# A change to a kernel

A Trainium2 kernel in raw Bass. Each change is traced through the code before it is run; then its result is given, and at the end why.

## The inputs

From the reference program:

~~~python
kernel_name = 'mk_gnn_ffn_d1_gnn_r32_c3d6ba'
~~~

The reference program's inputs, by name, type and shape:

~~~text
x: float32 [3125, 256]
src: int32 [53125]
dst: int32 [53125]
edge_attr_64: float32 [53125, 64]
node_vec1: float32 [3125, 1]
L0_gnn_W_self: float32 [256, 256]
L0_gnn_W_func: float32 [256, 256]
L0_gnn_W_att: float32 [1, 576]
L0_ffn_router_w: float32 [8, 256]
L0_ffn_w1: float32 [8, 682, 256]
L0_ffn_w2: float32 [8, 256, 682]
L0_ffn_w3: float32 [8, 682, 256]
~~~

## The kernel

This version passes the check below. Parts that the changes do not touch are left out, as marked.

~~~python
from contextlib import ExitStack
import concourse.bass as bass
from concourse import mybir
P = 128
N, C, EDGES, EF = 3125, 256, 53125, 64
E, H = 8, 682
TILES = -(-N // P)
NP = TILES * P
G = 512
KG = G // P
LOADS = 8
GROUPS = -(-EDGES // (LOADS * G)) * LOADS
RING = 4
PAIRS = GROUPS * TILES
PAD_DST = TILES * P
AHEAD = 12
BATCH = 4
# ... lines 18 to 20 left out
SETTLED = 12
# ... lines 22 to 29 left out
PART_LOADS = [(a // W_GROUPS, b // W_GROUPS) for a, b in PARTS]
# ... lines 31 to 33 left out
ZR = C + 2
TR = C + E
X_SLOTS = TILES * C // (KG * ZR)
KC = C // P
HC = [(a, min(P, H - a)) for a in range(0, H, P)]
NH = len(HC)
# ... lines 40 to 43 left out
HPAD = NH * P
W1_AT, W3_AT, W2_AT = 0, KC * H, 2 * KC * H
WE = W2_AT + NH * C
RAW = 3
PIECES = ((0, 2 * WE // 3), (2 * WE // 3, WE))
CHUNKS = [(i * WE // 8, (i + 1) * WE // 8) for i in range(8)]
SLOTS = (2 * N + E * (P - 1)) // P
DUMP = NP
# ... lines 52 to 56 left out
EXPERTS_AFTER = (44,)
PEEL = GROUPS // AHEAD
# ... lines 59 to 65 stand in the diff
assert GROUPS <= P and PAIRS % LOADS == 0 and AHEAD % BATCH == 0 and GROUPS % BATCH == 0
# ... lines 67 to 73 stand in the diff
    ttab = nc.dram_tensor("ttab", [NP, TR], fp32, kind="Internal").ap()
    with ExitStack() as ctx:
        def sb(name, shape, dt=fp32):
            return ctx.enter_context(nc.sbuf_tensor(name, shape, dt))
        def sem(name):
            return ctx.enter_context(nc.semaphore(name))
# ... lines 80 to 84 left out
        acc = sb("acc", [P, (TILES + 1) * ZR])
        late = sb("late", [P, LATE])
        ident = sb("ident", [P, P])
        iota_row = sb("iota_row", [P, P])
        before = sb("before", [P, P])
# ... lines 90 to 97 left out
        node_id = sb("node_id", [P, TILES])
        valid = sb("valid", [P, TILES])
        thr = sb("thr", [P, TILES])
        scal = sb("scal", [P, TILES * 3])
        den_col = sb("den_col", [P, TILES])
        eps = sb("eps", [P, 1])
# ... lines 104 to 106 left out
        logits = sb("logits", [P, TILES * E])
        first_of = sb("first_of", [1, 2, GROUPS], i32)
        flag = sb("flag", [1, 1], i32)
        split_next = sb("split_next", [1, SLOTS], i32)
        expert_of = sb("expert_of", [1, SLOTS], i32)
# ... lines 112 to 122 stand in the diff
            if len(shape) == 2:
                v = v.rearrange("p (a b) -> p a b", b=shape[1])
            return v, at + words
# ... lines 126 to 207 left out
        e_lo, o = carve(Wf, o, [2, G])
        prob_n, o = carve(Wf, o, [2, G])
# ... lines 210 to 230 stand in the diff
        exp_cmp, o = carve(acc, o, [SLOTS, E - 1])
# ... lines 232 to 244 stand in the diff
        y_out, o = carve(late, o, [2, C])
        y_part, o = carve(late, o, [C])
        assert o <= LATE
        o = behind
        ex, o = carve(late, o, [TILES, E])
        probs, o = carve(late, o, [TILES, E])
# ... lines 251 to 258 stand in the diff
        cum_ex, o = carve(late, o, [E, TILES])
        slot, o = carve(late, o, [E, TILES])
        tmp_ej, o = carve(late, o, [E, TILES])
        t25, o = carve(late, o, [6, TILES])
# ... lines 263 to 268 left out
        hidT_lo = operands[:, 4 * C + NH * P:4 * C + 2 * NH * P]
        split_pairs = split_w[:, :].rearrange("p (b w) -> p b w", w=WE)
        scal_by_tile = scal[:, :].rearrange("p (t c) -> p t c", c=3)
        xg_flat = xg[:, :, :].rearrange("p a b -> p (a b)")
# ... lines 273 to 279 stand in the diff
        att_padded = sem("att_padded")
        w_copied = sem("w_copied")
# ... lines 282 to 313 left out
        stream_over = sem("stream_over")
# ... lines 315 to 323 left out
        x2_ready = sem("x2_ready")
# ... lines 325 to 339 left out
        gates_stored = sem("gates_stored")
        choice_ready = sem("choice_ready")
# ... lines 342 to 348 stand in the diff
        lo_split = [sem(f"lo_split{p}") for p in range(2)]
        finish_over = sem("finish_over")
# ... lines 351 to 367 left out
        passed = {str(eng.engine): sem(f"passed{n}") for n, eng in enumerate((nc.vector, nc.gpsimd))}
        with ExitStack() as way:
# ... lines 370 to 390 left out
            sums_psum = way_sem("sums_psum")
            sums_added = way_sem("sums_added")
            next_added = way_sem("next_added")
            run_marks_in = [way_sem(f"run_marks_in{k}") for k in range(AHEAD // BATCH)]
        with ExitStack() as way:
# ... lines 396 to 414 left out
            sum_psum = way_sem("sum_psum")
# ... lines 416 to 452 left out
        def raw(e, piece):
            a, b = PIECES[piece]
            return Wf[:, bass.ds((e % RAW) * WE + a, b - a)]
        def split(e, part, piece):
            a, b = PIECES[piece]
            return split_w[:, bass.ds((e % 2) * (2 * WE) + (part * WE + a), b - a)]
        def split_hi(eng, e):
            for piece in range(2):
                nc.scalar.activation(split(e, 0, piece), raw(e, piece), ACT.Copy).then_inc(hi_split, 1)
        def split_lo(eng, v, e, piece):
            eng.wait_ge(hi_split, 2 * e + (1 + piece))
            if not isinstance(e, int):
                eng.wait_ge(lo_split[piece], e)
                held(eng)
            elif e > 0:
# ... lines 468 to 473 stand in the diff
            e = eng.value_load(split_next[0:1, bass.ds(t, 1)], min_val=0, max_val=E - 1)
# ... lines 475 to 477 left out
        def once(eng, value):
            return value if isinstance(value, int) else eng.snap(value)
# ... lines 480 to 490 left out
        def tiled(stage):
            def at_group(t, k, r):
                j = r * NODE_RING + k // BATCH
                if k % BATCH or (isinstance(j, int) and j >= TILES):
                    return
                stage(j, k // BATCH, r)
            return at_group
# ... lines 498 to 504 left out
        def _(sp):
# ... lines 506 to 564 left out
            def in_order():
# ... lines 566 to 581 left out
                def marks_load(t, k, r):
# ... lines 583 to 585 left out
                    slot = k // BATCH
                    if at_least(t, AHEAD):
                        sp.wait_ge(runs_ready, b - AHEAD // BATCH + 1)
                    for i, (of, lo) in enumerate(((0, 0), (0, 1), (1, 2), (1, 1))):
                        sp.dma_start(run_marks[slot][0:BC, i * P:(i + 1) * P],
# ... lines 591 to 597 stand in the diff
                later_vectors(W_LOADS)
# ... lines 599 to 609 left out
                def loaded(n, k, r):
                    sp.wait_ge(src_dst_loaded[k], 32 * (r + 1))
                    sp.sem_inc(dst_here_now, 1)
                run(sp, PAIRS, LOADS, 2, [(0, load), (2, loaded)])
                sp.wait_ge(stream_over, 1)
                run(sp, TILES, NODE_RING, TILES // NODE_RING, [(0, node_load)])
# ... lines 616 to 628 stand in the diff
            for e in range(RAW, E):
                for piece in range(2):
                    sp.wait_ge(lo_split[piece], e + 1 - RAW)
                for n, (a, b) in enumerate(CHUNKS):
                    sp.dma_start(W[:, e % RAW, a:b], experts[e, :, a:b]).then_inc(experts_in[e % RAW], 16)
                    sp.wait_ge(experts_in[e % RAW], 16 * (1 + len(CHUNKS) * (e // RAW - 1) + n + 1))
                sp.sem_inc(raw_in, 1)
            sp.wait_ge(dump_stored, 16)
            sp.wait_ge(y_added, 16 * SLOTS)
        @block.gpsimd
        def _(pool):
# ... lines 640 to 645 left out
            nc.gpsimd.affine_select(out=ident[:, :], in_=ident[:, :], compare_op=ALU.not_equal, fill=1.0,
                                    base=0, pattern=[[-1, P]], channel_multiplier=1).then_inc(pool_consts, 1)
            nc.gpsimd.affine_select(out=before[:, :], in_=before[:, :], compare_op=ALU.is_gt, fill=0.0,
                                    base=0, pattern=[[1, P]], channel_multiplier=-1).then_inc(pool_consts, 1)
            nc.gpsimd.affine_select(out=mirror[:, :], in_=mirror[:, :], compare_op=ALU.not_equal, fill=1.0,
                                    base=1 - P, pattern=[[1, P]], channel_multiplier=1).then_inc(pool_consts, 1)
            nc.gpsimd.iota(io_i, pattern=[[1, P]], base=0, channel_multiplier=0).then_inc(pool_consts, 1)
# ... lines 653 to 673 left out
            def general():
                pool.wait_ge(edge_score_ready, len(PARTS))
                def gather(n, k, r):
                    if at_least(n, LOADS):
                        pool.wait_ge(sum_psum, n - LOADS + 1)
# ... lines 679 to 685 left out
                def add_s1(n, k, r):
                    pool.wait_ge(load_gathered[k], 16 * KG * (r + 1))
                    nc.gpsimd.tensor_tensor(q[:, k * KG:(k + 1) * KG], edge_score[:, cols(group(n), KG)],
# ... lines 689 to 704 stand in the diff
                    pool.wait_ge(y_added, 16 * t)
                nc.gpsimd.indirect_dma_start(
                    out=out, out_offset=bass.IndirectOffsetOnAxis(ap=slot_rows[:, 2 * t + 1:2 * t + 2], axis=0),
                    in_=y_out[:, k % 2, :], in_offset=None, compute_op=ALU.add).then_inc(y_added, 16)
            def gather_rows(t, k, r):
                if at_least(t, RING):
                    pool.wait_ge(y_ready, t - RING + 1)
                nc.gpsimd.indirect_dma_start(
                    out=xg[:, k, :], out_offset=None, in_=ttab,
                    in_offset=bass.IndirectOffsetOnAxis(ap=slot_rows[:, 2 * t:2 * t + 1], axis=0))\
                    .then_inc(row_gathered[k], 16)
            def lo_piece(t, k, r):
# ... lines 717 to 722 stand in the diff
        @block.scalar
        def _(act):
            act.wait_ge(eps_ready, 1)
            def root(t):
                act.wait_ge(stats_ready, t + 1)
                nc.scalar.activation(std[:, t:t + 1], mv2a[:, t, 1:2], ACT.Sqrt, bias=eps[:, 0:1]).then_inc(std_ready, 1)
# ... lines 729 to 733 left out
            def s_copy(n):
                a, m = BLOCKS[n]
                act.wait_ge(s1_psum, n + 1)
                two = ps[5 + n % 2][:, 0:m // P * 2].rearrange("p (t two) -> p two t", two=2)
                nc.scalar.activation(scal_by_tile[:, a // P:(a + m) // P, 0], two[:, 1, :], ACT.Copy).then_inc(z_ready, 1)
                nc.scalar.activation(rows[:, a // P:(a + m) // P, C], two[:, 0, :], ACT.Copy).then_inc(z_ready, 1)
            def s2_copy(n):
                a, m = BLOCKS[n]
                act.wait_ge(s2_psum, n + 1)
                nc.scalar.activation(s2_row[:, a:a + m], ps[2 + n % 2][:, 0:m], ACT.Copy).then_inc(s2_spread, 1)
# ... lines 744 to 794 left out
            def hn2T_copy(j, k, r):
# ... lines 796 to 799 left out
            def x2_store(j, k, r):
                act.wait_ge(x2_ready, j + 1)
                act.dma_start(out[cols(j, P), :], x2[:, k, :]).then_inc(both_stored[k], 16)
            def hn2_store(j, k, r):
                act.wait_ge(hn2_ready, j + 1)
                act.dma_start(ttab[cols(j, P), 0:C], hn[:, k, :]).then_inc(both_stored[k], 16)
            def in_order():
                def later_scores(t, k, r):
# ... lines 808 to 810 left out
                def back_copy(t, k, r):
# ... lines 812 to 816 left out
                    nc.scalar.activation(back_sb, ps[4][:, 0:2 * BC], ACT.Copy).then_inc(back_ready, 1)
                def exps(t, k, r):
# ... lines 819 to 821 left out
                    nc.scalar.activation(prob[:, k * KG:k * KG + BC], below, ACT.Exp).then_inc(prob_ready, 1)
# ... lines 823 to 828 stand in the diff
                                                    bias=dst_at[:, cols(t * KG + c, 1)], scale=-1.0)
                    last.then_inc(dist_ready, 1)
                def spread(t, k, r):
                    act.wait_ge(neg_ready, batch(k, r) + 1)
                    act.wait_ge(dist_ready, t + 1)
                    if at_least(t, 3):
                        act.wait_ge(sums_psum, t - 2)
                    for c in range(BY_ACT):
                        at = k * KG + c
                        last = nc.scalar.activation(prob_hot[:, k % 3, c * P:(c + 1) * P], dist[:, k % 2, c * P:(c + 1) * P],
                                                    ACT.Relu, bias=prob[:, at:at + 1], scale=prob_neg[:, at:at + 1])
                    last.then_inc(hot_prob, 1)
                run(act, GROUPS, AHEAD, PEEL, [(7, exps), (7, spread), (6, back_copy), (6, distance), (0, later_scores),
# ... lines 842 to 848 stand in the diff
                def q_copy(s, k, r):
# ... lines 850 to 852 left out
                    nc.scalar.activation(q_step[:, k, :], q[:, cols(s % LOADS, KG)], ACT.Copy).then_inc(q_ready, 1)
                def exps(s, k, r):
# ... lines 855 to 864 left out
                    nc.scalar.activation(corr[:, k:k + 1], bias[:, b, 2:3], ACT.Exp).then_inc(exps_done, 1)
                def probT_copy(s, k, r):
                    act.wait_ge(probT_psum, s + 1)
                    if at_least(s, 2):
                        act.wait_ge(sum_psum, s - 1)
                    nc.scalar.activation(probT[:, k % 2, :], ps[2 + k % 2][:, 0:G], ACT.Copy)\
                        .then_inc(probT_ready, 1)
# ... lines 872 to 884 stand in the diff
                    act.wait_ge(raw_in, e + 1)
                    split_hi(act, e)
# ... lines 887 to 898 left out
            def hidT_copy(t, k, r):
# ... lines 900 to 902 left out
                nc.scalar.activation(hidT_hi[:, 0:4 * P], ps[6][:, 0:4 * P], ACT.Copy).then_inc(hidT_hi_ready, 1)
                nc.scalar.activation(hidT_hi[:, 4 * P:6 * P], ps[7][:, 0:2 * P], ACT.Copy).then_inc(hidT_hi_ready, 1)
# ... lines 905 to 911 left out
        def _(pe):
            mm, tr = nc.tensor.matmul, nc.tensor.transpose
# ... lines 914 to 929 left out
            def s_of(t):
# ... lines 931 to 934 left out
                at = 2 * (t - n * KG)
# ... lines 936 to 962 left out
            def scores_of(n):
                part = [b > n for a, b in PART_LOADS].index(True)
# ... lines 965 to 1013 left out
            def in_order():
                def later_scores(t, k, r):
# ... lines 1016 to 1020 left out
                def score_rows_of(t, k, r):
                    if k % BATCH:
                        return
                    at = k * KG
# ... lines 1025 to 1067 left out
            def general():
# ... lines 1069 to 1087 left out
                def weighted(s, k, r):
                    b = k % 2
                    at = once(pe, (s % LOADS) * (KG * ZR))
# ... lines 1091 to 1096 left out
                    last.then_inc(sum_psum, 1)
# ... lines 1098 to 1100 left out
            pe.wait_ge(choice_ready, 1)
            pe.wait_ge(pool_consts, 3)
# ... lines 1103 to 1112 stand in the diff
                return pe.value_load(expert_of[0:1, bass.ds(t, 1)], min_val=0, max_val=E - 1)
            def tokens_T(t, k, r):
# ... lines 1115 to 1118 left out
            def up(e, k, lo, n, banks):
                at = once(pe, (e % 2) * (2 * WE) + lo)
# ... lines 1121 to 1128 left out
            tile_expert = []
            def up_first(t, k, r):
# ... lines 1131 to 1138 stand in the diff
            def up_second(t, k, r):
                e = tile_expert.pop()
# ... lines 1141 to 1143 left out
            def hidden_T(t, k, r):
# ... lines 1145 to 1147 left out
                    pe.wait_ge(hidT_lo_ready, t)
                for i, (a, n) in enumerate(HC):
# ... lines 1150 to 1156 stand in the diff
                def high(i):
                    return mm(ps[5][:, 0:2 * C].rearrange("p (b c) -> p b c", c=C), hidT_hi[:, i * P:(i + 1) * P],
                              split_pairs[:, bass.ds(two, 2), W2_AT + i * C:W2_AT + (i + 1) * C],
                              start=(i == 0), stop=(i == NH - 1))
# ... lines 1161 to 1166 left out
                high(NH - 1).then_inc(y_psum, 1)
            run(pe, SLOTS, RING, 1, [(1, up_first), (2, hidden_T), (0, tokens_T), (1, up_second), (2, down)])
        @block.vector
        def _(dve):
            v = nc.vector
            count = [0]
            def link(ins):
                count[0] += 1
                ins.then_inc(chain, 1)
                dve.wait_ge(chain, count[0])
            v.memset(eps[:, :], EPS).then_inc(eps_ready, 1)
# ... lines 1178 to 1228 left out
            v.tensor_reduce(bad[:, 4:5], bad[:, 0:4], AX.X, ALU.max).then_inc(bad_ready, 1)
# ... lines 1230 to 1233 left out
            v.tensor_scalar(flag[0:1, :], ps[7][0:1, 0:1], 0.0, None, ALU.is_gt).then_inc(way_ready, 1)
# ... lines 1235 to 1244 left out
            for i in range(2):
                link(v.tensor_tensor(row_marks[0:GROUPS, i, :], row_int[0:GROUPS, 2 * i, :], row_int[0:GROUPS, 2 * i + 1, :],
                                     ALU.not_equal))
# ... lines 1248 to 1253 stand in the diff
                dve.wait_ge(w_back, part + 1)
                v.tensor_copy(edge_score[:, a * KG:b * KG].rearrange("p (g c) -> p c g", c=KG),
                              ps[1][:, 0:(b - a) * KG].rearrange("p (c g) -> p c g", c=KG)).then_inc(edge_score_ready, 1)
                dve.wait_ge(edge_score_ready, part + 1)
# ... lines 1258 to 1265 left out
            def x_plus_hn(j, k, r):
                dve.wait_ge(x_loaded[k], 48 * (r + 1))
                v.tensor_tensor(x_hn[:, k, :], x_in[:, k, :], hn_in[:, k, :], ALU.add).then_inc(xhn_ready, 1)
            def where_edge(j, k, r):
                dve.wait_ge(hs_psum, j + 1)
                dve.wait_ge(idle_ready, j + 1)
                v.scalar_tensor_tensor(idle[:, k, :], ps[6][:, 0:C], has_edge[:, cols(j, 1)], idle[:, k, :],
                                       ALU.mult, ALU.add).then_inc(or_idle, 1)
# ... lines 1274 to 1298 left out
            def in_order():
                near = iota_row[:, 0:WIN].unsqueeze(1).to_broadcast([P, KG, WIN])
                at_window = []
                def later_scores(t, k, r):
# ... lines 1303 to 1353 left out
                def spread_rest(t, k, r):
                    dve.wait_ge(prob_ready, batch(k, r) + 1)
                    if at_least(t, 3):
                        dve.wait_ge(sums_psum, t - 2)
                    for c in range(BY_ACT, KG):
                        at = k * KG + c
# ... lines 1360 to 1368 left out
                def add_sums(t, k, r):
# ... lines 1370 to 1372 left out
                    at = tile_at(dve, t - 1)
                    dve.wait_ge(sums_psum, t + 1)
                    if isinstance(t, int) and t == 1:
                        dve.wait_ge(ones_set, 2)
                    if at_least(u, 1):
                        dve.wait_ge(sums_added, u)
                        dve.wait_ge(next_added, u)
# ... lines 1380 to 1385 stand in the diff
                        pairs = min(pairs, GROUPS // 2)
                    dve.wait_ge(sums_added, pairs)
                    dve.wait_ge(next_added, pairs)
                    den_of(j, k, r)
                run(dve, GROUPS, AHEAD, PEEL, [(5, runs), (7, largest), (0, plus_s1), (7, shifted_down), (9, add_sums),
                                               (0, s2_at), (SETTLED + 9, tiled(settled_den)),
                                               (SETTLED + 14, tiled(where_edge)), (0, s2_sum),
                                               (SETTLED + 13, tiled(x_plus_hn)), (SETTLED + 14, tiled(residual)),
# ... lines 1394 to 1400 stand in the diff
                    scores_kept(part)
                dve.wait_ge(ones_set, 2)
                v.memset(scal_by_tile[:, :, 2], NO_MAX).then_inc(scal_set, 1)
                v.tensor_scalar(scal_by_tile[:, :, 1], scal_by_tile[:, :, 0], SLOPE, None, ALU.mult).then_inc(scal_set, 1)
                dve.wait_ge(scal_set, 2)
                def mask_of(s, k, r):
                    dve.wait_ge(dst_here_now, s + 1)
                    v.tensor_scalar(mask[:, k % 2, :], dst_in[:, cols(s % LOADS, G)], node(s),
                                    MASKED, ALU.not_equal, ALU.mult).then_inc(masked, 1)
# ... lines 1410 to 1425 left out
                def new_max(s, k, r):
# ... lines 1427 to 1432 left out
                    v.tensor_scalar(bias[:, k % 2, :], terms(s), small[:, k, 3:4], None,
                                    ALU.subtract).then_inc(bias_ready, 1)
# ... lines 1435 to 1443 left out
                def add_sum(s, k, r):
                    dve.wait_ge(sum_psum, s + 1)
                    if at_least(s, 1):
                        dve.wait_ge(acc_done, s)
                    at = acc[:, cols(tile(s), ZR)]
                    v.scalar_tensor_tensor(at, at, corr[:, k:k + 1], ps[4 + k % 2][:, 0:ZR], ALU.mult, ALU.add)\
                        .then_inc(acc_done, 1)
                run(dve, PAIRS, RING, 2, [(1, largest), (2, keep_max), (0, mask_of), (1, with_s2),
                                          (SUM_LAG, add_sum), (1, leaky), (2, probs_of), (1, new_max)])
                dve.wait_ge(acc_done, PAIRS)
# ... lines 1454 to 1459 stand in the diff
            def over_e(a):
# ... lines 1461 to 1468 stand in the diff
            dve.wait_ge(exp_ready, 1)
# ... lines 1470 to 1489 stand in the diff
            link(v.reciprocal(t25[:, 5, :], t25[:, 5, :]))
            link(v.tensor_tensor(gates, probs, both, ALU.mult))
            link(v.tensor_tensor(gates, gates, over_e(t25[:, 5, :]), ALU.mult))
            v.memset(tick[:, :], 0.0).then_inc(gates_ready, 1)
# ... lines 1494 to 1565 stand in the diff
                    .then_inc(hid_a_ready, 1)
            def hid_second(t, k, r):
                dve.wait_ge(silu_b, t + 1)
                v.tensor_tensor(hid[:, k % 2, H + HALF_P - REST:H + HALF_P], s_act[:, H - REST:H], ps[3][:, HB - REST:HB],
                                ALU.mult).then_inc(hid_b_ready, 1)
                v.tensor_tensor(hid[:, k % 2, HA:H], s_act[:, HA:H], ps[3][:, 0:HB], ALU.mult)\
                    .then_inc(hid_b_ready, 1)
            def xT_low(t, k, r):
                dve.wait_ge(xT_ready, t + 1)
                at = slice((k % 2) * C, (k % 2 + 1) * C)
                v.tensor_tensor(xT_lo[:, at], ps[4][:, 0:C], xT_hi[:, at].bitcast(fp32), ALU.subtract)\
                    .then_inc(xT_lo_ready, 1)
            def hidT_low(t, k, r):
                if at_least(t, 1):
                    dve.wait_ge(y_psum, t)
                for bank, lo, hi, copied in ((ps[6], 0, 4, 1), (ps[7], 4, 5, 2)):
                    dve.wait_ge(hidT_hi_ready, 2 * t + copied)
                    at = slice(lo * P, hi * P)
# ... lines 1584 to 1654 left out
~~~

## The check

Each version is built for the chip and then run in the instruction-level simulator with its race detector on. The run must end, and the outputs must be finite and agree with the reference within bounds. A version can fail by a data race, a semaphore race, a deadlock, NaN or inf, wrong values, a read of memory that it has not written, or a refusal by the build. The simulator fills memory that was never written with NaN and refuses most reads of bytes that still belong to an earlier tile.

## Change 1, to the kernel above

~~~diff
--- before.py
+++ after.py
@@ -59,7 +59,11 @@
 SP_PEEL = GROUPS // AHEAD
 S2 = 2 * TILES
 RE = TILES * E
-LATE = max(S2 * SLOTS + H + 2 * HPAD + NH * P + 2 * C, KC * NP)
+HALF_ROWS = 2048
+BY_Q = 10
+HI_AT = (119, 122, 123)
+LOW_AT = 127
+LATE = max(S2 * SLOTS // 2 + H + 2 * HPAD + NH * P + 2 * C, KC * NP)
 EPS = 1e-5
 MASKED = -1e30
 NO_MAX = -1e26
@@ -67,7 +71,7 @@
 assert SLOTS % RING == 0 and GROUPS % 2 == 0 and SETTLED % BATCH == 0
 def build(nc, x, src, src_batch, dst, dst_by_edge, dst_ends, mark_rows, wt, w_func, w_func_t, w_self_t, att_nodes, att_edge,
           router, experts, out):
-    fp32, i32, bf16, fp32r = mybir.dt.float32, mybir.dt.int32, mybir.dt.bfloat16, mybir.dt.float32r
+    fp32, i32, fp16, fp32r = mybir.dt.float32, mybir.dt.int32, mybir.dt.float16, mybir.dt.float32r
     ALU, ACT, AX = mybir.AluOpType, mybir.ActivationFunctionType, mybir.AxisListType
     ztab = nc.dram_tensor("ztab", [NP, ZR], fp32, kind="Internal").ap()
     marks_tab = nc.dram_tensor("marks_tab", [2, QE + 2, P], fp32, kind="Internal").ap()
@@ -112,11 +116,18 @@
         slot_rows = sb("slot_rows", [P, SLOTS * 2], i32)
         xg = sb("xg", [P, RING, TR])
         tick = sb("tick", [P, 1])
+        iota_h = sb("iota_h", [P, P], fp16)
+        token_val = sb("token_val", [P, TILES])
+        no_node = sb("no_node", [P, TILES])
+        thr0 = sb("thr0", [P, TILES])
+        exp_neg = sb("exp_neg", [P, E])
+        dump_p = sb("dump_p", [P, 1])
+        exp_warm = sb("exp_warm", [P, 1])
         def carve(region, at, shape, dt=fp32):
             n = 1
             for d in shape:
                 n *= d
-            words = n if dt != bf16 else n // 2
+            words = n if dt != fp16 else n // 2
             v = region[:, at:at + words]
             if dt != fp32:
                 v = v.bitcast(dt)
@@ -210,21 +221,14 @@
         probT, o = carve(Wf, o, [2, G])
         dst_in, o = carve(Wf, o, [LOADS * G], i32)
         assert o <= RAW * WE
-        ohr, o = carve(acc, 0, [S2, P], bf16)
-        oht, o = carve(acc, o, [S2, SLOTS], bf16)
-        iota_b, o = carve(acc, o, [P], bf16)
+        ohr, o = carve(acc, 0, [S2, P], fp16)
         slots_f, o = carve(acc, o, [S2])
         slots_i, o = carve(acc, o, [S2], i32)
         st_i, o = carve(acc, o, [S2], i32)
         sr_i, o = carve(acc, o, [S2], i32)
         st_f, o = carve(acc, o, [S2])
         sr_f, o = carve(acc, o, [S2])
-        st_b, o = carve(acc, o, [S2], bf16)
-        sr_b, o = carve(acc, o, [S2], bf16)
-        tile_b, o = carve(acc, o, [S2], bf16)
-        io_slot, o = carve(acc, o, [SLOTS], i32)
-        slot_no, o = carve(acc, o, [SLOTS])
-        slot_b, o = carve(acc, o, [SLOTS], bf16)
+        below_zero, o = carve(acc, o, [SLOTS])
         tok, o = carve(acc, o, [SLOTS])
         unused, o = carve(acc, o, [SLOTS])
         row_f, o = carve(acc, o, [SLOTS])
@@ -232,13 +236,8 @@
         exp_f, o = carve(acc, o, [SLOTS])
         split_f, o = carve(acc, o, [SLOTS])
         behind_f, o = carve(acc, o, [SLOTS])
-        p_plus1, o = carve(acc, o, [1])
-        dump_p, o = carve(acc, o, [1])
-        io_p, o = carve(acc, o, [1], i32)
-        exp_neg, o = carve(acc, o, [E])
-        io_e, o = carve(acc, o, [E], i32)
         assert o <= TILES * ZR
-        moving, behind = carve(late, 0, [S2, 2 * SLOTS], bf16)
+        moving, behind = carve(late, 0, [S2, SLOTS], fp16)
         o = behind
         s_act, o = carve(late, o, [H])
         hid, o = carve(late, o, [2, HPAD])
@@ -251,8 +250,9 @@
         rest, o = carve(late, o, [TILES, E])
         eq, o = carve(late, o, [TILES, E])
         cand, o = carve(late, o, [TILES, E])
-        top0, o = carve(late, o, [TILES, E])
-        top1, o = carve(late, o, [TILES, E])
+        top_slot, o = carve(late, o, [2, TILES * E])
+        tops, o = carve(late, o, [2, TILES * E])
+        top0, top1 = (tops[:, c, :].rearrange("p (t e) -> p t e", e=E) for c in range(2))
         both, o = carve(late, o, [TILES, E])
         gates, o = carve(late, o, [TILES, E])
         cum, o = carve(late, o, [E, TILES])
@@ -273,7 +273,6 @@
         ps = [ctx.enter_context(nc.psum_tensor(f"bank{b}", [P, 512], fp32)) for b in range(8)]
         pool_consts = sem("pool_consts")
         blank = sem("blank")
-        late_ramps = sem("late_ramps")
         eps_ready = sem("eps_ready")
         vec_loaded = [sem(f"vec_loaded{k}") for k in range(W_RING)]
         vec_used = sem("vec_used")
@@ -342,7 +341,9 @@
         rank_psum = sem("rank_psum")
         onehot_ready = sem("onehot_ready")
         token_psum = sem("token_psum")
+        rows_ready = sem("rows_ready")
         slots_ready = sem("slots_ready")
+        choice_consts = sem("choice_consts")
         experts_in = [sem(f"experts_in{k}") for k in range(RAW)]
         raw_in = sem("raw_in")
         hi_split = sem("hi_split")
@@ -468,6 +469,16 @@
                 eng.wait_ge(lo_split[piece], e)
             v.tensor_tensor(split(e, 1, piece), raw(e, piece), split(e, 0, piece).bitcast(fp32), ALU.subtract)\
                 .then_inc(lo_split[piece], 1)
+        def third(part):
+            m = (PIECES[0][1] - PIECES[0][0]) // 3
+            return slice(part * m, (part + 1) * m if part < 2 else PIECES[0][1] - PIECES[0][0])
+        def first_hi_part(part):
+            last = nc.scalar.activation(split(0, 0, 0)[:, third(part)], raw(0, 0)[:, third(part)], ACT.Copy)
+            if part == 2:
+                last.then_inc(hi_split, 1)
+        def first_lo_part(v, part):
+            return v.tensor_tensor(split(0, 1, 0)[:, third(part)], raw(0, 0)[:, third(part)],
+                                   split(0, 0, 0).bitcast(fp32)[:, third(part)], ALU.subtract)
         def at_new_expert(eng, t, work):
             if isinstance(t, int) and t == 0:
                 return
@@ -591,7 +602,8 @@
                                      marks_tab[of, bass.ds(b * BC + lo, BC), :]).then_inc(run_marks_in[slot], 16)
                 run(sp, GROUPS, AHEAD, SP_PEEL, [(0, src_load), (0, vectors_later), (0, marks_load),
                                                  (SETTLED + 13, tiled(node_load))])
-                sp.wait_ge(stream_over, 1)
+                sp.wait_ge(sums_added, GROUPS // 2)
+                sp.wait_ge(next_added, GROUPS // 2)
                 for e in range(len(EXPERTS_AFTER), RAW):
                     expert_load(e)
             def general():
@@ -616,13 +628,15 @@
                 for e in range(RAW):
                     expert_load(e)
             branch(sp, in_order, general)
-            for e in range(RAW):
-                sp.wait_ge(experts_in[e], 16)
-                sp.sem_inc(raw_in, 1)
+            sp.wait_ge(experts_in[0], 16)
+            sp.sem_inc(raw_in, 1)
             sp.wait_ge(logit_ready, TILES)
             for k in range(NODE_RING):
                 sp.wait_ge(both_stored[k], 32 * uses(k))
             sp.sem_inc(finish_over, 1)
+            for e in range(1, RAW):
+                sp.wait_ge(experts_in[e], 16)
+                sp.sem_inc(raw_in, 1)
             sp.wait_ge(gates_ready, 1)
             sp.dma_start(ttab[:, C:TR].rearrange("(t p) e -> p t e", p=P), gates).then_inc(gates_stored, 16)
             sp.wait_ge(gates_stored, 16)
@@ -689,16 +703,12 @@
                                             zg[:, k * KG:(k + 1) * KG, C], ALU.add).then_inc(q_of_load, 1)
                 run(pool, PAIRS, LOADS, 2, [(0, gather), (1, add_s1)])
             branch(pool, in_order, general)
-            pool.wait_ge(x2_ready, TILES)
-            nc.gpsimd.iota(io_slot, pattern=[[1, SLOTS]], base=0, channel_multiplier=0).then_inc(late_ramps, 1)
-            nc.gpsimd.iota(io_p, pattern=[[0, 1]], base=1, channel_multiplier=1).then_inc(late_ramps, 1)
-            nc.gpsimd.iota(io_e, pattern=[[1, E]], base=-E, channel_multiplier=0).then_inc(late_ramps, 1)
             pool.wait_ge(finish_over, 1)
             pool.wait_ge(gates_stored, 16)
             pool.wait_ge(dump_stored, 16)
             for k in range(NODE_RING):
                 pool.wait_ge(both_stored[k], 32 * uses(k))
-            pool.wait_ge(slots_ready, 1)
+            pool.wait_ge(rows_ready, 1)
             def add(t, k, r):
                 pool.wait_ge(y_ready, t + 1)
                 if at_least(t, 1):
@@ -717,6 +727,7 @@
                 at_new_expert(pool, t, lambda e: split_lo(pool, nc.gpsimd, e, 1))
             def second_expert(t, k, r):
                 if isinstance(t, int) and t == RING - 1:
+                    pool.wait_ge(slots_ready, 1)
                     for piece in range(2):
                         split_lo(pool, nc.gpsimd, 1, piece)
             run(pool, SLOTS, RING, SLOTS // RING, [(0, gather_rows), (4, add), (0, second_expert), (5, lo_piece)])
@@ -823,6 +834,13 @@
                     act.wait_ge(prob_ready, batch(k, r) + 1)
                     nc.scalar.activation(prob_neg[:, k * KG:k * KG + BC], prob[:, k * KG:k * KG + BC], ACT.Copy,
                                          scale=-1.0).then_inc(neg_ready, 1)
+                def first_hi(t, k, r):
+                    for part, at in enumerate(HI_AT):
+                        if isinstance(t, int) and t == at - SETTLED - 7:
+                            if part == 0:
+                                act.wait_ge(raw_in, 1)
+                                act.wait_ge(sums_psum, GROUPS)
+                            first_hi_part(part)
                 def distance(t, k, r):
                     for c in range(BY_ACT):
                         last = nc.scalar.activation(dist[:, k % 2, c * P:(c + 1) * P], iota_row[:, :], ACT.Abs,
@@ -842,7 +860,8 @@
                                                (SETTLED + 12, tiled(aggT_copy)), (SETTLED + 10, tiled(share_of)),
                                                (SETTLED + 10, tiled(idle_of)), (SETTLED + 16, tiled(std2)),
                                                (SETTLED + 15, tiled(x2_store)), (SETTLED + 18, tiled(hn_second)),
-                                               (SETTLED + 20, tiled(hn2T_copy)), (SETTLED + 19, tiled(hn2_store))])
+                                               (SETTLED + 20, tiled(hn2T_copy)), (SETTLED + 19, tiled(hn2_store)),
+                                               (SETTLED + 7, first_hi)])
             def general():
                 for part in range(1, len(PARTS)):
                     scores_copy(part)
@@ -872,13 +891,18 @@
                 run(act, PAIRS, RING, 2, [(0, q_copy), (2, exps), (3, probT_copy)])
                 run(act, TILES, NODE_RING, TILES // NODE_RING, [(0, share_of), (1, aggT_copy), (0, idle_of), (3, std2), (3, x2_store),
                                                    (4, hn_second), (4, hn2_store), (5, hn2T_copy)])
+                act.wait_ge(raw_in, 1)
+                act.wait_ge(sum_psum, PAIRS)
+                for part in range(3):
+                    first_hi_part(part)
             branch(act, in_order, general)
+            nc.scalar.activation(exp_warm[:, :], eps[:, :], ACT.Exp)
             act.wait_ge(shifted, 1)
             nc.scalar.activation(ex, probs, ACT.Exp).then_inc(exp_ready, 1)
             act.wait_ge(finish_over, 1)
-            for e in range(2):
-                act.wait_ge(raw_in, e + 1)
-                split_hi(act, e)
+            nc.scalar.activation(split(0, 0, 1), raw(0, 1), ACT.Copy).then_inc(hi_split, 1)
+            act.wait_ge(raw_in, 2)
+            split_hi(act, 1)
             act.wait_ge(slots_ready, 1)
             def hi_parts(t, k, r):
                 def work(e):
@@ -1103,10 +1127,10 @@
             chosen = both.rearrange("p t e -> p e t")
             mm(ps[0][:, 0:RE], before[:, :], chosen, start=True, stop=True)
             mm(ps[1][:, 0:RE], ones[:, 0:P], chosen, start=True, stop=True).then_inc(rank_psum, 1)
-            pe.wait_ge(onehot_ready, 1)
             for q in range(S2):
-                last = mm(ps[2][:, 0:2 * SLOTS], ohr[:, q, :], moving[:, q, :], start=(q == 0),
-                          stop=(q == S2 - 1))
+                if q % BY_Q == 0:
+                    pe.wait_ge(onehot_ready, q // BY_Q + 1)
+                last = mm(ps[2][:, 0:SLOTS], ohr[:, q, :], moving[:, q, :], start=(q == 0), stop=(q == S2 - 1))
             last.then_inc(token_psum, 1)
             pe.wait_ge(slots_ready, 1)
             def expert(t):
@@ -1131,8 +1155,7 @@
                 e = once(pe, expert(t))
                 tile_expert.append(e)
                 pe.wait_ge(xT_lo_ready, t + 1)
-                for piece in range(2):
-                    pe.wait_ge(lo_split[piece], e + 1)
+                pe.wait_ge(lo_split[0], e + 1)
                 if at_least(t, 1):
                     pe.wait_ge(hid_a_ready, t)
                 up(e, k, 0, HA, (ps[0], ps[1])).then_inc(up_a_psum, 1)
@@ -1150,7 +1173,9 @@
                     last = tr(ps[6 + i // 4][:, (i % 4) * P:(i % 4 + 1) * P], hid[:, k % 2, a:a + P], ident[:, :])
                 last.then_inc(hidT_psum, 1)
             def down(t, k, r):
-                two = once(pe, (expert(t) % 2) * 2)
+                e = once(pe, expert(t))
+                two = once(pe, (e % 2) * 2)
+                pe.wait_ge(lo_split[1], e + 1)
                 pe.wait_ge(hidT_hi_ready, 2 * (t + 1))
                 if at_least(t, 1):
                     pe.wait_ge(y_ready, t)
@@ -1248,6 +1273,14 @@
                 v.tensor_scalar(row_marks[0:GROUPS, i, :], row_marks[0:GROUPS, i, :], MASKED, None, ALU.mult)\
                     .then_inc(row_marks_ready, 1)
             v.memset(tick[:, :], 0.0).then_inc(early_free, 1)
+            v.tensor_copy(iota_h[:, :], iota_row[:, :])
+            v.tensor_scalar(no_node[:, :], valid[:, :], -2.0 * E, 2.0 * E, ALU.mult, ALU.add)
+            v.tensor_scalar(thr0[:, :], thr[:, :], -float(P), None, ALU.add)
+            v.tensor_scalar(exp_neg[:, :], iota_row[:, 0:E], -float(E), None, ALU.add)
+            v.tensor_scalar(dump_p[:, :], node_id[:, 0:1], float(DUMP - (HALF_ROWS - 1)), None, ALU.add)
+            link(v.tensor_scalar(token_val[:, :], node_id[:, :], float(HALF_ROWS), None, ALU.is_ge))
+            link(v.scalar_tensor_tensor(token_val[:, :], node_id[:, :], -float(HALF_ROWS), token_val[:, :], ALU.add, ALU.add))
+            v.tensor_tensor(token_val[:, :], token_val[:, :], valid[:, :], ALU.mult).then_inc(choice_consts, 1)
             dve.wait_ge(s2_spread, len(BLOCKS))
             def scores_kept(part):
                 a, b = PARTS[part]
@@ -1380,6 +1413,11 @@
                     for to, of, done in ((at, here_first, sums_added), (at + ZR, here_next, next_added)):
                         v.scalar_tensor_tensor(acc[:, bass.ds(to, ZR)], ps[2 + k // 2 % 2][:, 0:ZR], of[:, cols(t - 1, 1)],
                                                acc[:, bass.ds(to, ZR)], ALU.mult, ALU.add).then_inc(done, 1)
+                def first_low(t, k, r):
+                    if isinstance(t, int) and t == LOW_AT - SETTLED - 15:
+                        dve.wait_ge(hi_split, 1)
+                        for part in range(2):
+                            first_lo_part(v, part)
                 def settled_den(j, k, r):
                     pairs = j * (BATCH // 2) + SETTLED // 2
                     if isinstance(j, int):
@@ -1394,7 +1432,7 @@
                                                (0, plus_s2), (SETTLED + 15, tiled(stats2)), (SETTLED + 17, tiled(inv_std2)),
                                                (0, leaky), (SETTLED + 15, tiled(mean_var2)),
                                                (SETTLED + 17, tiled(neg_mean2)), (SETTLED + 22, tiled(logit_copy)),
-                                               (7, spread_rest), (0, later_scores)])
+                                               (7, spread_rest), (0, later_scores), (SETTLED + 15, first_low)])
                 v.memset(tick[:, :], 0.0).then_inc(stream_over, 1)
             def general():
                 for part in range(1, len(PARTS)):
@@ -1454,6 +1492,9 @@
                 v.memset(tick[:, :], 0.0).then_inc(stream_over, 1)
                 run(dve, TILES, NODE_RING, TILES // NODE_RING, [(0, den_of), (0, x_plus_hn), (2, where_edge), (2, residual), (2, stats2),
                                                    (2, mean_var2), (3, inv_std2), (3, neg_mean2), (6, logit_copy)])
+                dve.wait_ge(hi_split, 1)
+                for part in range(2):
+                    first_lo_part(v, part)
             branch(dve, in_order, general)
             dve.wait_ge(logit_ready, TILES)
             lg = logits[:, :].rearrange("p (t e) -> p t e", e=E)
@@ -1461,8 +1502,7 @@
                 return a.unsqueeze(2).to_broadcast([P, TILES, E])
             def flat(a):
                 return a.rearrange("p a b -> p (a b)")
-            dve.wait_ge(late_ramps, 3)
-            link(v.tensor_copy(exp_neg, io_e))
+            dve.wait_ge(choice_consts, 1)
             link(v.tensor_reduce(t25[:, 0, :], lg, AX.X, ALU.max))
             link(v.tensor_tensor(probs, lg, over_e(t25[:, 0, :]), ALU.subtract))
             v.memset(tick[:, :], 0.0).then_inc(shifted, 1)
@@ -1470,20 +1510,18 @@
             link(v.tensor_reduce(t25[:, 1, :], ex, AX.X, ALU.add))
             link(v.reciprocal(t25[:, 1, :], t25[:, 1, :]))
             link(v.tensor_tensor(probs, ex, over_e(t25[:, 1, :]), ALU.mult))
-            en = exp_neg.unsqueeze(1).to_broadcast([P, TILES, E])
+            en = exp_neg[:, :].unsqueeze(1).to_broadcast([P, TILES, E])
             for c, (of, top) in enumerate(((probs, top0), (rest, top1))):
                 best = t25[:, 2 + c, :]
                 link(v.tensor_reduce(best, of, AX.X, ALU.max))
                 link(v.tensor_tensor(eq, of, over_e(best), ALU.is_ge))
                 link(v.tensor_tensor(cand, eq, en, ALU.mult))
                 link(v.tensor_reduce(t25[:, 4, :], cand, AX.X, ALU.min))
+                link(v.tensor_tensor(t25[:, 4, :], t25[:, 4, :], no_node[:, :], ALU.add))
                 link(v.tensor_tensor(top, en, over_e(t25[:, 4, :]), ALU.is_equal))
                 if c == 0:
                     link(v.scalar_tensor_tensor(flat(rest), flat(top0), -2.0, flat(probs), ALU.mult, ALU.add))
             link(v.tensor_tensor(both, top0, top1, ALU.add))
-            for top in (top0, top1):
-                v.tensor_tensor(top, top, over_e(valid[:, :]), ALU.mult)
-            link(v.tensor_tensor(both, both, over_e(valid[:, :]), ALU.mult))
             v.memset(tick[:, :], 0.0).then_inc(choice_ready, 1)
             link(v.tensor_tensor(t25[:, 5, :], t25[:, 2, :], t25[:, 3, :], ALU.add))
             link(v.tensor_scalar(t25[:, 5, :], t25[:, 5, :], 1e-9, None, ALU.add))
@@ -1494,72 +1532,58 @@
             dve.wait_ge(rank_psum, 1)
             link(v.tensor_tensor_scan(flat(cum), ones[:, 0:RE], ps[1][:, 0:RE], 0.0, ALU.mult, ALU.add))
             link(v.tensor_tensor(flat(cum_ex), flat(cum), ps[1][:, 0:RE], ALU.subtract))
+            v.tensor_tensor(flat(slot), flat(cum_ex), ps[0][:, 0:RE], ALU.add)
             link(v.tensor_tensor(e8[:, 0, :], cum[:, :, TILES - 1], cum_ex[:, :, 0], ALU.subtract))
-            link(v.tensor_scalar(t25[:, 0, :], thr[:, :], -float(P), None, ALU.add))
             link(v.tensor_tensor(tmp_ej, e8[:, 0, :].unsqueeze(2).to_broadcast([P, E, TILES]),
-                                 t25[:, 0, :].unsqueeze(1).to_broadcast([P, E, TILES]), ALU.is_gt))
+                                 thr0[:, :].unsqueeze(1).to_broadcast([P, E, TILES]), ALU.is_gt))
             link(v.tensor_reduce(e8[:, 1, :], tmp_ej, AX.X, ALU.add))
             link(v.tensor_scalar(e8[:, 1, :], e8[:, 1, :], 1.0, None, ALU.max))
             link(v.tensor_tensor_scan(e8[:, 2, :], ones[:, 0:E], e8[:, 1, :], 0.0, ALU.mult, ALU.add))
             link(v.tensor_tensor(e8[:, 3, :], e8[:, 2, :], e8[:, 1, :], ALU.subtract))
             link(v.scalar_tensor_tensor(e8[:, 4, :], e8[:, 3, :], float(P), cum_ex[:, :, 0], ALU.mult,
                                         ALU.subtract))
-            link(v.tensor_tensor(flat(slot), flat(cum_ex), ps[0][:, 0:RE], ALU.add))
             link(v.tensor_tensor(slot, slot, e8[:, 4, :].unsqueeze(2).to_broadcast([P, E, TILES]), ALU.add))
+            by_tile = slot.rearrange("p e t -> p t e")
             for c, top in enumerate((top0, top1)):
-                link(v.tensor_tensor(cand, top, slot.rearrange("p e t -> p t e"), ALU.mult))
-                link(v.tensor_reduce(slots_f[:, c * TILES:(c + 1) * TILES], cand, AX.X, ALU.add))
+                last = v.tensor_tensor(top_slot[:, c, :].rearrange("p (t e) -> p t e", e=E), top, by_tile, ALU.mult)
+            link(last)
+            link(v.tensor_reduce(slots_f, top_slot.rearrange("p c (t e) -> p (c t) e", e=E), AX.X, ALU.add))
             link(v.tensor_copy(slots_i, slots_f))
             v.tensor_scalar(st_i, slots_i, 7, None, ALU.logical_shift_right)
             link(v.tensor_scalar(sr_i, slots_i, P - 1, None, ALU.bitwise_and))
             v.tensor_copy(st_f, st_i)
             link(v.tensor_copy(sr_f, sr_i))
-            link(v.tensor_scalar(sr_f, sr_f, 1.0, None, ALU.add))
-            for c in range(2):
-                a = sr_f[:, c * TILES:(c + 1) * TILES]
-                link(v.tensor_tensor(a, a, valid[:, :], ALU.mult))
-                v.tensor_copy(tile_b[:, c * TILES:(c + 1) * TILES], iota_row[:, 0:TILES])
-            link(v.tensor_scalar(sr_f, sr_f, -1.0, None, ALU.add))
-            v.tensor_copy(sr_b, sr_f)
-            v.tensor_copy(st_b, st_f)
-            v.tensor_copy(iota_b, iota_row[:, :])
-            link(v.tensor_copy(slot_no, io_slot))
-            v.tensor_copy(slot_b, slot_no)
-            link(v.tensor_copy(p_plus1, io_p))
-            link(v.tensor_scalar(dump_p, p_plus1, float(DUMP), None, ALU.add))
-            v.tensor_tensor(ohr, iota_b.unsqueeze(1).to_broadcast([P, S2, P]),
-                            sr_b.unsqueeze(2).to_broadcast([P, S2, P]), ALU.is_equal)
-            link(v.tensor_tensor(oht, slot_b.unsqueeze(1).to_broadcast([P, S2, SLOTS]),
-                                 st_b.unsqueeze(2).to_broadcast([P, S2, SLOTS]), ALU.is_equal))
-            v.tensor_tensor(moving[:, :, 0:SLOTS], oht, tile_b.unsqueeze(2).to_broadcast([P, S2, SLOTS]),
-                            ALU.mult)
-            link(v.tensor_scalar(moving[:, :, SLOTS:2 * SLOTS], oht, p_plus1, None, ALU.mult))
-            v.memset(tick[:, :], 0.0).then_inc(onehot_ready, 1)
+            for q in range(S2):
+                v.tensor_scalar(ohr[:, q, :], iota_h[:, :], sr_f[:, q:q + 1], None, ALU.is_equal)
+                last = v.tensor_scalar(moving[:, q, :], iota_h[:, 0:SLOTS], st_f[:, q:q + 1],
+                                       token_val[:, q % TILES:q % TILES + 1], ALU.is_equal, ALU.mult)
+                if q % BY_Q == BY_Q - 1:
+                    last.then_inc(onehot_ready, 1)
+            dve.wait_ge(token_psum, 1)
+            v.tensor_scalar(unused, ps[2][:, 0:SLOTS], 0.0, None, ALU.is_equal)
+            link(v.tensor_scalar(below_zero, ps[2][:, 0:SLOTS], 0.0, None, ALU.is_lt))
+            link(v.scalar_tensor_tensor(tok, ps[2][:, 0:SLOTS], float(HALF_ROWS - 1), below_zero, ALU.add, ALU.add))
+            link(v.scalar_tensor_tensor(row_f, unused, dump_p[:, 0:1], tok, ALU.mult, ALU.add))
+            pair = slot_rows[:, :].rearrange("p (t c) -> p t c", c=2)
+            v.tensor_copy(pair[:, :, 0], tok)
+            link(v.tensor_copy(pair[:, :, 1], row_f))
+            v.memset(tick[:, :], 0.0).then_inc(rows_ready, 1)
+            slot_no = iota_row[:, 0:SLOTS]
             link(v.tensor_tensor(exp_cmp, e8[:, 3, 1:E].unsqueeze(1).to_broadcast([P, SLOTS, E - 1]),
                                  slot_no.unsqueeze(2).to_broadcast([P, SLOTS, E - 1]), ALU.is_le))
             link(v.tensor_reduce(exp_f, exp_cmp, AX.X, ALU.add))
-            link(v.tensor_copy(expert_of[0:1, :], exp_f[0:1, :]))
-            link(v.memset(split_f, 0.0))
-            link(v.tensor_scalar(behind_f, exp_f, 1.0, None, ALU.add))
+            v.tensor_copy(expert_of[0:1, :], exp_f[0:1, :])
+            v.memset(split_f[:, 0:1], 0.0)
+            v.tensor_scalar(behind_f, exp_f, 1.0, None, ALU.add)
+            link(v.tensor_tensor(split_f[:, 1:SLOTS], exp_f[:, 1:SLOTS], exp_f[:, 0:SLOTS - 1], ALU.subtract))
             link(v.scalar_tensor_tensor(behind_f, exp_f, float(E - 1), behind_f, ALU.is_lt, ALU.mult))
-            link(v.tensor_tensor(split_f[:, 1:SLOTS], exp_f[:, 1:SLOTS], exp_f[:, 0:SLOTS - 1], ALU.subtract))
             link(v.tensor_tensor(split_f, split_f, behind_f, ALU.mult))
             link(v.tensor_copy(split_next[0:1, :], split_f[0:1, :]))
-            dve.wait_ge(token_psum, 1)
-            link(v.tensor_copy(tok, ps[2][:, SLOTS:2 * SLOTS]))
-            link(v.scalar_tensor_tensor(tok, ps[2][:, 0:SLOTS], float(P), tok, ALU.mult, ALU.add))
-            link(v.tensor_scalar(tok, tok, -1.0, None, ALU.add))
-            link(v.tensor_scalar(unused, tok, 0.0, None, ALU.is_lt))
-            link(v.scalar_tensor_tensor(row_f, unused, dump_p, tok, ALU.mult, ALU.add))
-            link(v.tensor_scalar(tok, tok, 0.0, None, ALU.max))
-            pair = slot_rows[:, :].rearrange("p (t c) -> p t c", c=2)
-            v.tensor_copy(pair[:, :, 0], tok)
-            link(v.tensor_copy(pair[:, :, 1], row_f))
+            first_lo_part(v, 2).then_inc(lo_split[0], 1)
+            dve.wait_ge(gates_stored, 16)
             link(v.memset(hid[:, :, H:HPAD], 0.0))
-            dve.wait_ge(gates_stored, 16)
             v.memset(tick[:, :], 0.0).then_inc(slots_ready, 1)
-            for piece in range(2):
-                split_lo(dve, v, 0, piece)
+            split_lo(dve, v, 0, 1)
             def hid_first(t, k, r):
                 dve.wait_ge(silu_a, t + 1)
                 v.tensor_tensor(hid[:, k % 2, 0:HA], s_act[:, 0:HA], ps[1][:, 0:HA], ALU.mult)\
~~~

### Trace

1. Hunks in order.
- Constants: HI_AT, LOW_AT, BY_Q, HALF_ROWS; LATE halves its `moving` term.
- bf16 becomes fp16. New SBUF tensors: iota_h, token_val, no_node, thr0, exp_neg, dump_p, exp_warm.
- `acc` carve loses oht, tile_b, io_* and others, and gains below_zero. `late` carve: moving [S2, SLOTS], top_slot, tops.
- Semaphores: late_ramps goes; rows_ready and choice_consts come.
- third, first_hi_part and first_lo_part split expert 0's piece 0 into three parts.
- SP: waits on sums_added/next_added instead of stream_over; raw_in increments are regrouped around finish_over.
- Pool: ramps removed; rows_ready before the gathers; slots_ready in second_expert.
- ACT: first_hi stage at lag SETTLED+7; tail of the general way; exp_warm; remaining splits.
- PE: onehot_ready by tens, ps[2] width SLOTS; lo_split[1] wait moved to down.
- DVE: constants, first_low stage at lag SETTLED+15, top selection, slots, tokens, reordered tail.

2. Numbers. TILES = 25, NP = 3200, S2 = 50, RE = 200. SLOTS = (6250 + 1016)//128 = 56. GROUPS = ceil(53125/4096)*8 = 13*8 = 104. AHEAD = 12, SETTLED = 12. H = 682, NH = 6, HPAD = 768, WE = 2728 + 1536 = 4264.

3. Do the fp16 tokens decode? Below 2048, token_val = node - 2048, from -2048 to -1. From 2048 up it is node - 2047, at least 1. All are exact in fp16, and 0 means unused. Decode adds 2047 and `below_zero`: -2048 gives 0, -1 gives 2047, 1 gives 2048. An unused slot has tok = 2047, a valid ttab row, and row_f = (p + 3200 - 2047) + 2047 = 3200 + p, the old dump row. Values hold.

4. Padding nodes: no_node is 16 where valid is 0, so t25[4] is at least 8 and never equals an `en` of -8..-1. Both tops are zero there. Their slot is 0, but token_val is 0, so nothing is added to the sum.

5. New DVE operands. `v.tensor_scalar(moving[:, q, :], iota_h[:, 0:SLOTS], st_f..., token_val...)` has two [P,1] fp32 scalars. The Trainium skill's VectorE page requires two pointer scalars of one instruction to share a dtype, and they do. top_slot's "p (c t) e" merges, since 25*8 = 200 is the stride of c. scalar_tensor_tensor reads only one PSUM tensor, ps[2]. PE waits onehot_ready 1..5 for q = 0,10,..,40; DVE increments at q = 9,..,49, five times. Balanced.

6. Unlinked DVE writes. no_node, thr0, exp_neg and dump_p precede the token_val chain and the choice_consts increment, and `dve.wait_ge(choice_consts, 1)` stands before their reads. slot is written unlinked, but the linked e8 instructions follow it before it is read. unused is followed by linked below_zero before row_f. The VectorE queue is strict FIFO, so waiting on a later instruction covers these. Writers of iota_row, valid, thr and node_id are left out.

7. Late overlay. behind = 1400. From there: ex 0, probs 200, rest 400, eq 600, cand 800, top_slot 1000, tops 1400, both 1800, gates 2000..2200, cum 2200. hid starts at 682, so its padding is 1364..1450 and 2132..2218, which hits gates. The new tail has `dve.wait_ge(gates_stored, 16)` before `v.memset(hid[:, :, H:HPAD], 0.0)`, so the DMA read of gates is over. LATE stays at KC*NP = 6400; y_part ends near 4386.

8. Later expert splits. Pool's second_expert needs hi_split 3 and 4: first_hi_part gives 1, piece 1 gives 2, split_hi(act, 1) gives 3 and 4. It also needs lo_split[0] and lo_split[1] at 1: DVE gives the first before slots_ready and the second after it, with no dependence on Pool in between. This closes provided that first_hi_part really increments hi_split in the stream.

9. Does it? The increment is only at part 2: `if part == 2: last.then_inc(hi_split, 1)`. In the in-order way, first_hi calls part p when `t == at - SETTLED - 7`. For HI_AT = (119, 122, 123) that is t = 100, 103, 104. The stage runs in `run(act, GROUPS, AHEAD, PEEL, ...)`, whose groups are t = 0..103. The third value is one past the last group.

10. Could run() hand stages a t of 104, for instance by rounding up to 108? Its body is left out. The printed counts speak against it. `pairs = min(pairs, GROUPS // 2)` in settled_den caps at 52, since j = 24 would ask for 54; with 108 groups there would be 54 pairs and no need for the cap. The node runs also take TILES = 25 with ring 3, where x2_store indexes `out[cols(j, P), :]` with no guard of its own, so the run must stop at its count. The guard in tiled concerns j = 25, which arises from t = 100 inside the range. Thus part 0 runs at t = 100, part 1 at t = 103, part 2 never.

11. The consequence on DVE: first_low fires at t = 127 - 12 - 15 = 100, in range, and executes `dve.wait_ge(hi_split, 1)`. The next hi_split increment on ACT is `nc.scalar.activation(split(0, 0, 1), raw(0, 1), ACT.Copy).then_inc(hi_split, 1)`, after the branch and after `act.wait_ge(shifted, 1)`. DVE increments shifted only after its own stream and `logit_ready`. DVE waits for ACT and ACT for DVE: a cycle on every schedule of this way.

12. Is ACT's earlier wait also a problem? At t = 100 it waits raw_in 1 and sums_psum 104. SP gives raw_in after sums_added 52 and expert 0's load, and DVE's add_sums at lag 9 is done by step 112, before first_low at 127. That closes.

13. The general way calls all three parts in a loop, so its hi_split reaches 1 and it would not hang here. Which way the inputs take depends on a flag whose computation is left out; the in-order stream, with its hand-placed expert loads, is evidently the way meant for these inputs. SP's earlier load of experts 1 and 2 into Wf rests on the in-order layout, which is left out.

14. Ranking: the missing third of first_hi is certain whenever the in-order way is taken and run() stops at GROUPS. No fault in values or overlays was found before it. The forecast is a deadlock, with DVE waiting on hi_split and ACT on shifted.

Verdict before the run: it deadlocks (chance of passing: 17 in 100).

### Result

The version deadlocked.

~~~text
DeadlockException: Deadlock detected!
simulate(): machine quiescent with 13 timeline(s) still parked — deadlock:
  Core 0: DVE waits for ACT, ACT waits for DVE.
  The program has branches, so an instruction said to be still to come may never run.
  Core 0: DVE is stuck at I-19533 (TensorTensor, kernel.py:480): hi_split (Sem192) is 0 and must be >= 1. ACT I-8731 (Activation, kernel.py:903) would add 1, but comes 1 instruction after I-8729, where ACT is stuck; 16 more instructions would add to it.
[cut]
~~~

## Trying a fix

Steps 9 to 11 found it: `HI_AT`'s 123 asks for group 104, so part 2 never runs and hi_split stays 0. DVE I-19533 needs 1; ACT, stuck at I-8729, adds it only at I-8731. One more group of lag keeps all three parts within the stream.

~~~diff
--- before.py
+++ after.py
@@ -837,5 +837,5 @@
                 def first_hi(t, k, r):
                     for part, at in enumerate(HI_AT):
-                        if isinstance(t, int) and t == at - SETTLED - 7:
+                        if isinstance(t, int) and t == at - SETTLED - 8:
                             if part == 0:
                                 act.wait_ge(raw_in, 1)
@@ -862,5 +862,5 @@
                                                (SETTLED + 15, tiled(x2_store)), (SETTLED + 18, tiled(hn_second)),
                                                (SETTLED + 20, tiled(hn2T_copy)), (SETTLED + 19, tiled(hn2_store)),
-                                               (SETTLED + 7, first_hi)])
+                                               (SETTLED + 8, first_hi)])
             def general():
                 for part in range(1, len(PARTS)):
~~~

With lag 20 the three parts fall on groups 99, 102 and 103, still at steps 119, 122 and 123, so hi_split reaches 1 before `first_low` at step 127. Later counts become 2, 3 and 4 as the split waits expect. The new risk is part 2 writing split_w while a left-out stage still uses those bytes; the tail, never reached so far, may also hide a fault. A pass is more likely than not. Chance of passing: 75 in 100.

The patched version passed the check.

The run passed, confirming the off-by-one lag; the patched version was not run on a chip. The patch cures the fault and gives up no overlap: the parts stay at steps 119, 122 and 123. The forecast's "the tail, never reached so far" is too wide: ACT already stood in its tail, past the branch. The feared clash in `split_w` was a guess at left-out stages. No other fault showed on the in-order way; the general way was not exercised.

## Why change 1 failed

The deciding rule is the code's: a wait hangs when the only increments left to meet it come after a wait for what the waiting engine raises only after its own wait. Without part 2's increment, DVE's wait for `hi_split` can be met only by ACT's later one, which follows ACT's wait for `shifted`, and DVE raises `shifted` only after its own wait. A stage's lag is taken off its slot, and the group that results has to lie below `GROUPS`. Before the change, `split_hi` stood after the branch, outside any group test, so its increments were always emitted. A chip would hang as well; the Trainium skill's page on debugging hangs names unsatisfiable semaphore waits as a usual cause.

The trace in hindsight. The trace's forecast of a deadlock was right, and steps 9 to 11 decided it.

Step 10 rested on the left-out body of `run()`, inferred from the cap `GROUPS // 2` (24 * 2 + 6 = 54 against 52). Step 13 rested on the left-out part of the flag's computation. The first result bears out both: `hi_split` at 0, with ACT stuck past the branch, means that the in-order way was taken and that part 2 did not run. The patched version, which only moves the parts one group earlier at the same slots, passed. The trace named no second fault, and none showed.

To carry over. When stages placed at fixed slots of a software pipeline are added, subtract the lag from every slot and check that each resulting trip lies from 0 to below the loop's count, above all the one that carries the only semaphore increment.
